# A change to a kernel

A Trainium2 kernel in Tile. Each change is traced through the code before it is run; then its result is given, and at the end why.

## The inputs

From the reference program:

~~~python
kernel_name = 'mk_sandwich_d1_jaxref_r4_0d2776'
~~~

The reference program's inputs, by name, type and shape:

~~~text
L0_attn_hidden_states: float32 [1, 2048, 1024]
L0_attn_Wq: float32 [1024, 1024]
L0_attn_Wk: float32 [1024, 1024]
L0_attn_Wv: float32 [1024, 1024]
L0_attn_Wo: float32 [1024, 1024]
L0_ffn_gate_codes: int32 [2752, 1024]
L0_ffn_gate_scales: float32 [2752, 16]
L0_ffn_up_codes: int32 [2752, 1024]
L0_ffn_up_scales: float32 [2752, 16]
L0_ffn_down_codes: int32 [1024, 2752]
L0_ffn_down_scales: float32 [1024, 43]
~~~

## The kernel

This version passes the check below. Parts that the changes do not touch are left out, as marked.

~~~python
from functools import partial
import numpy as np
import concourse.bass as bass
import concourse.tile as tile
from concourse import mybir
from concourse._compat import with_exitstack
from concourse.masks import make_identity
F32 = mybir.dt.float32
FR = mybir.dt.float32r
BF = mybir.dt.bfloat16
I32 = mybir.dt.int32
AF = mybir.ActivationFunctionType
ALU = mybir.AluOpType
AX = mybir.AxisListType
PSUM = bass.MemoryType.PSUM
DRAM = bass.MemoryType.DRAM
S = 2048
E = 1024
D = 64
W = 160
I = 2752
P = 128
KE = E // P
NT = S // P
NC = S // 512
NIT = 22
EPS = 1e-5
BESIDE = 12
EARLY = 1000
STEP = 4
STARTUP = 4
MOST = 16
X_TAGS = (("xc",) * 4, ("pa", "pa", "xc", "xc"), ("xc", "xc", "pa", "pa"), ("xc",) * 4)
LAG = 3
FILL = ((-12, 0), (14, 304), (130, 912), (290, 1520), (430, 2128), (438, 2128), (643, 2704))
MASK = -1.0e9
L0 = (0.30380719900131226, -1.0)
L2 = (0.1301555633544922, 0.2558603286743164)
L4 = (0.09966795146465302, 0.11423042416572571)
L6 = (0.09105003625154495, 0.09105003625154495)
L8 = (0.08134990185499191, 0.07958029955625534)
L10 = (0.0918029397726059, 0.06250642240047455)
L12 = (0.12190717458724976, -0.046918854117393494)
L14 = (0.2770431637763977, -0.9393021464347839)
def it_cols(it):
    return 256 if it < NIT - 1 else 128
@with_exitstack
def block_kernel(ctx, tc, x, wq, wk, wv, wo, gu_codes, gu_scales, d_codes, d_scales, cos_sin, out):
    nc = tc.nc
    V, A, G, T = nc.vector, nc.scalar, nc.gpsimd, nc.tensor
    load = nc.sync.dma_start
    const = ctx.enter_context(tc.tile_pool(name="const", bufs=1))
    small = ctx.enter_context(tc.tile_pool(name="small", bufs=4))
    dram = ctx.enter_context(tc.tile_pool(name="dram", bufs=1, space=DRAM))
    sb = ctx.enter_context(tc.tile_pool(name="sb", bufs=1))
    ps = ctx.enter_context(tc.tile_pool(name="ps", bufs=1, space=PSUM))
    SLOTS = {"hd": (7, 8), "w": (3, 8), "xc": (4, 8), "pa": (6, 8), "pb": (2, 4), "f4": (4, 4), "pw": (3, 4), "t2": (3, 2), "ol": (1, 2)}
    BANKS = {"F": 1, "S": 3, "T": 3, "O": 1}
    BANK_ORDER = ("F", "S", "S", "S", "T", "T", "T", "O")
    def f32(ap):
        return ap.bitcast(F32)
    def slot(tag, shape, dtype, name):
        assert int(np.prod(shape[1:])) * 4 <= SLOTS[tag][1] * 1024, (tag, shape)
        return sb.tile(shape, dtype, tag=tag, name=name, bufs=SLOTS[tag][0])
    def bank(tag, name="bk"):
        return ps.tile([P, 512], F32, tag=tag, name=name, bufs=BANKS[tag])
    turn = [0]
    def any_bank():
        turn[0] += 1
        return bank(BANK_ORDER[turn[0] % 8])
    made = slot("t2", [P, P], F32, "made")
    make_identity(nc, made)
    ident_r = const.tile([P, P], FR, name="ident_r")
    V.tensor_copy(ident_r, made)
    ident = f32(ident_r)
    masks = []
    for name, pattern, mult in (("mask_q", -1, 1), ("mask_k", 1, -1)):
        mf = slot("t2", [P, P], F32, "mask_f")
        G.memset(mf, 0.0)
        G.affine_select(out=mf, in_=mf, compare_op=ALU.is_ge, fill=MASK, base=0, pattern=[[pattern, P]], channel_multiplier=mult)
        masks.append(const.tile([P, P], FR, name=name))
        V.tensor_copy(masks[-1], mf)
    mask_q, mask_k = masks
    nhalf = const.tile([P, 1], F32, name="nhalf")
    G.memset(nhalf, -0.5)
    bias_of = {}
    for ab in (L2, L4, L6, L8, L10, L12, L14):
        bias_of[ab] = const.tile([P, 1], F32, tag=f"b{len(bias_of)}", name="bias")
        G.memset(bias_of[ab], ab[1])
# ... lines 90 to 95 stand in the diff
        T.matmul(o, lhsT=w[:, 1], rhs=xx[:, 0], start=False, stop=last)
        return r
# ... lines 98 to 104 stand in the diff
        mv = small.tile([P, 2], F32, tag="mv", name="mv")
        V.bn_aggr(mv, st.rearrange("p a b -> p (a b)"))
        ve = small.tile([P, 1], F32, tag="ve", name="ve")
# ... lines 108 to 116 stand in the diff
        A.activation(dst, src, AF.Identity, bias=stats[2], scale=stats[1])
    def transposed(row, parts):
        for g in range(0, KE, 4):
            pt = bank("T", "pt").rearrange("p (k n) -> p k n", k=4)
            for k in range(4):
                T.transpose(pt[:, k], row[:, (g + k) * P : (g + k + 1) * P], ident)
            for k in range(0, 4, 2):
                split(*parts((g + k) // 2), pt[:, k : k + 2])
    xd = [dram.tile([P, 4, 4, 2, 2, P], F32, tag=f"xd{c}", name=f"xd{c}") for c in range(NC)]
    yd = [dram.tile([P, E], F32, tag=f"yd{t}", name=f"yd{t}") for t in range(NT)]
    qs = [dram.tile([P, 2, S], F32, tag=f"qs{m}", name=f"qs{m}") for m in range(KE)]
    ks = [dram.tile([2, 2, D, S], F32, tag=f"ks{m}", name=f"ks{m}") for m in range(KE)]
    vs = [dram.tile([2, P, NT, P], F32, tag=f"vs{m}", name=f"vs{m}") for m in range(KE)]
    at = [dram.tile([D + 1, 2 * KE, 512], F32, tag=f"at{c}", name=f"at{c}") for c in range(NC)]
    rcp = [dram.tile([2 * KE, 512], F32, tag=f"rc{c}", name=f"rc{c}") for c in range(NC)]
    x1d = dram.tile([S, E], F32, tag="x1d", name="x1d")
    ind = [[dram.tile([P, 2, 2, 512], F32, tag=f"ind{g}_{k}", name=f"ind{g}_{k}") for k in range(NIT)] for g in range(2)]
    def load_w(n, m):
        wf = slot("f4", [P, KE, P], F32, "wf")
        load(wf, (wq, wk, wv)[n][:, m * P : (m + 1) * P].rearrange("(k p) n -> p k n", p=P))
        return wf
    def split_w(wf, tag):
        t = slot(tag, [P, 2, KE, P], FR, "w")
        for k in range(0, KE, STEP):
            src, hi, lo = wf[:, k : k + STEP], t[:, 0, k : k + STEP], t[:, 1, k : k + STEP]
# ... lines 142 to 163 stand in the diff
        load(tab, cos_sin[:, :, c * 512 : (c + 1) * 512])
        return tab
    GAP = object()
    def make_x(c, t, xt):
        for g in range(0, KE, 4):
            xs = slot("pw", [P, 2, 2, 2, P], FR, "xs")
            pt = bank("T", "pt").rearrange("p (k n) -> p k n", k=4)
            for k in range(4):
# ... lines 172 to 186 stand in the diff
                yield T.matmul(o, lhsT=w[k][:, 0], rhs=xx[1], start=False, stop=False)
                yield T.matmul(o, lhsT=w[k][:, 1], rhs=xx[0], start=False, stop=k == KE - 1)
            t1 = slot("t2", [P, 512], F32, "t1")
            if n == 0:
# ... lines 191 to 213 stand in the diff
        def values():
            pv = bank("T", "pv").rearrange("p (t n) -> p t n", t=4)
            for t in range(4):
                yield T.transpose(pv[:, t, :], t1[:, t * P : (t + 1) * P], ident)
            vo = slot("f4", [P, 2, 4, 2, D], FR, "vo")
# ... lines 219 to 229 stand in the diff
        tc.trace_state.cur_priority -= EARLY
        r = f(*args)
        tc.trace_state.cur_priority += EARLY
        return r
    xs = early(first_x)
    tab = load_tab(0)
    ws = {m: early(lambda m: [split_w(load_w(n, m), ("w", "pa")[m]) for n in range(3)], m) for m in range(2)}
    done = set()
    behind = ()
# ... lines 239 to 256 stand in the diff
        def line(ab):
            ln = slot("t2", [P, 512], F32, "ln")
            A.activation(ln, c8, AF.Identity, bias=bias_of[ab], scale=ab[0])
            return ln
        mp = slot("f4", [P, 2, 512], F32, "mp")
        m, p = mp[:, 0], mp[:, 1]
# ... lines 263 to 275 stand in the diff
        kk = 512 // w
        def columns_of(k0):
# ... lines 278 to 288 stand in the diff
        begin[h, J] = len(units)
        units += [(h, J, kb) for kb in range(4 * J + 4)]
    kv_of, q_of, pw_of, of = {}, {}, [], {}
    rings = {"ka": [3, 0, []], "kb": [2, 0, []]}
    v_room = []
    taken = {}
    def room(name, h, J):
        count, at_, tiles = rings[name]
        if at_ % 4 + J + 1 > 4:
            at_ += 4 - at_ % 4
        rings[name][1] = at_ + J + 1
        n = at_ // 4 % count
        if n == len(tiles):
            tiles.append(slot("hd", [P, S], FR, name))
            if name == "kb":
                G.memset(f32(tiles[n][:D]), 0.0)
                G.memset(f32(tiles[n][:1]), 1.0)
        b = at_ % 4
        used = range(at_ % (4 * count), at_ % (4 * count) + J + 1)
        assert all(taken.get((name, i), -99) <= step for i in used), (name, h, J, step)
        taken.update({(name, i): begin[h, J] + 4 * J + 4 for i in used})
        kv_of[name, h, J] = tiles[n][:, b * 512 : (b + J + 1) * 512]
        return kv_of[name, h, J]
    q_room = []
    def load_q(n, h, J):
        m, r, cs = h // 2, h % 2, slice(J * 512, J * 512 + 512)
        assert (m, J) in done, (h, J, step, spent)
        if n < 4 and n % 2 == 0:
            two = slot("pa", [P, 2, 2, 512], FR, "q")
            G.memset(f32(two[:D, :, 1]), 0.0)
            q_room.extend([two[:, 0], two[:, 1]])
        assert taken.get(n % 4, step) <= step
        taken[n % 4] = begin[h, J] + 4 * J + 4
        q = q_of[h, J] = q_room[n % 4]
        ka = room("ka", h, J)
        load(f32(ka), ks[m][r][:, :, : cs.stop].rearrange("a d s -> (a d) s"))
        load(f32(q[:D, 0]), qs[m][r * D : (r + 1) * D, 0, cs])
        load(f32(q[D:]), qs[m][r * D : (r + 1) * D, :, cs])
    def load_k(h, J):
        load(f32(room("kb", h, J)[D:]), ks[h // 2][h % 2, 0][:, : J * 512 + 512])
    def load_v(p, h, J, i):
        if p < 6 and p % 3 == 0:
            t = slot("hd", [P, 3, 4, W], FR, "va")
            G.memset(f32(t[:, :, :, P : P + 1]), 1.0)
            v_room.extend([t[:, j] for j in range(3)])
        assert taken.get(("va", p % 6), step) <= step, (p, h, J, i, step)
        taken["va", p % 6] = begin[h, J] + 4 * i + 4 + LAG + (J == 0)
        kv_of["va", h, J, i] = v_room[p % 6]
        load(f32(v_room[p % 6][:, :, :P]), vs[h // 2][h % 2][:, 4 * i : 4 * i + 4])
    tail = []
    def chain(mm):
        if tail:
# ... lines 341 to 347 stand in the diff
        diag = i == J
        s = bank("T", "mx")[:, : e - b]
        chain(T.matmul(s, lhsT=q[:, 0, j * P : (j + 1) * P], rhs=ka[:, b:e], start=True, stop=not diag))
        if diag:
            chain(T.matmul(s[:, e - b - P :], lhsT=ident_r, rhs=mask_q, start=False, stop=True))
        if (j, i) == (0, 0):
            mx_of[h, J] = small.tile([P, 4, 4], F32, tag="mxs", name="mxs")[:, :, : J + 1]
        mx = mx_of[h, J]
        V.tensor_reduce(mx[:, j, i : i + 1], s, AX.X, ALU.max, negate=True)
        if (j, i) == (3, J):
            nm = small.tile([P, 4], FR, tag="nm", name="nm")
            if J:
                V.tensor_reduce(nm, mx, AX.X, ALU.min)
            else:
                V.tensor_copy(nm, mx.rearrange("p a b -> p (a b)"))
            def row():
                r = bank("T", "row")
# ... lines 365 to 371 stand in the diff
    s_of = {}
    def probabilities(u, h, J, kb):
        q, ka, kb_ = q_of[h, J], kv_of["ka", h, J], kv_of["kb", h, J]
        cs, diag = columns_of(J, kb)
        ks_ = slice(kb * P, kb * P + P)
        s = bank("S", "s")
        chain(T.matmul(s[:, cs], lhsT=ka[:, ks_], rhs=q[:, 0, cs], start=True, stop=False))
        chain(T.matmul(s[:, cs], lhsT=kb_[:, ks_], rhs=q[:, 1, cs], start=False, stop=diag is None))
        if diag:
            chain(T.matmul(s[:, diag], lhsT=ident_r, rhs=mask_k, start=False, stop=True))
        A.activation(s[:, cs], s[:, cs], AF.Exp)
        s_of[u] = s
    def parts(u, h, J, kb):
        s, cs = s_of.pop(u), columns_of(J, kb)[0]
        if not pw_of:
            for _ in range(2):
                two = slot("pa", [P, 2, 2, 512], FR, "pw")
                pw_of.extend([two[:, 0], two[:, 1]])
        pw = pw_of[u % 4]
        split(pw[:, 0, cs], pw[:, 1, cs], s[:, cs])
    def weighted(u, h, J, kb):
        if kb == 0:
            of[h, J] = bank("O", "o")
        o, va, cs = of[h, J], kv_of["va", h, J, kb // 4][:, kb % 4], columns_of(J, kb)[0]
        pw = pw_of[u % 4]
        end = kb == 4 * J + 3
        chain(T.matmul(o[: D + 1, cs], lhsT=va[:, D : P + 1], rhs=pw[:, 0, cs], start=kb == 0, stop=False))
        chain(T.matmul(o[:D, cs], lhsT=va[:, :D], rhs=pw[:, 0, cs], start=False, stop=False))
        chain(T.matmul(o[: D + 1, cs], lhsT=va[:, D : P + 1], rhs=pw[:, 1, cs], start=False, stop=end))
        if not end:
# ... lines 402 to 425 stand in the diff
            load(f32(af[a * D : (a + 1) * D]), at[t // 4][:D, a::2, cs])
        rt = slot("pw", [P, KE, P], F32, "rt")
# ... lines 428 to 492 stand in the diff
                for _ in range(3):
# ... lines 494 to 509 stand in the diff
        work.setdefault(at_step, []).append((rank, len(work), f, args))
    pieces = 0
    for n, (h, J) in enumerate(order):
        b, nk = begin[h, J], 4 * J + 4
        at_ = b - nk - 8
        if n >= 4:
            at_ = max(at_, begin[order[n - 4]] + 4 * order[n - 4][1] + 4)
        put(at_, 0, load_q, n, h, J)
        put(b - 8, 0, load_k, h, J)
        for i in range(J + 1):
            put(b - 5 + 4 * i, 0, load_v, pieces, h, J, i)
            pieces += 1
        for a in range(nk):
            put(at_ + 4 + a * (b - 8 - at_) // nk, 2, maxima, h, J, a // (J + 1), a % (J + 1))
    for u, (h, J, kb) in enumerate(units):
        put(u, 1, probabilities, u, h, J, kb)
# ... lines 526 to 544 stand in the diff
                    if spent >= want:
                        break
                    mm = next(fill, GAP)
                    if mm is GAP:
                        break
                    chain(mm)
                    spent += 1
                if step < 20 or step % 3 == 0:
                    while (mm := next(beside, GAP)) is not GAP:
                        chain(mm)
# ... lines 555 to 562 stand in the diff
        for tag in tags:
            t = slot(tag, [P, 2, 2, 512], FR, "x2")
            x2t[c].append(t)
            x2[c] += [t[:, :, k] for k in range(2)]
    def fill_x2(t):
        if t not in early_y:
            load_y(t)
        y = early_y.pop(t)
        cs = slice(t % 4 * P, (t % 4 + 1) * P)
        transposed(y, lambda kp: [x2t[t // 4][kp][:, a, :, cs] for a in range(2)])
    def project_now(t, a2):
        for _ in project_out(t, a2, False):
            pass
    def gate_up(it, wt, w, c):
        g = any_bank()
        hl = slot("pb", [P, 2, 512], FR, "hl")
        def product(o, a):
            for k in range(KE):
                mm3(o, wt[k // 4][:, :, k % 4, a : a + P], x2[c][k], k == 0, k == KE - 1)
        product(g, 0)
        rows = P if w == 256 else D
        inter, hi = f32(hl[:rows, 1, :]), hl[:rows, 0, :]
        if w == 256:
            u = any_bank()
            product(u, P)
        else:
            u = f32(hi)
            A.copy(u, g[D:P, :])
        A.activation(inter, g[:rows], AF.Silu)
        V.tensor_tensor(inter, u, inter, ALU.mult)
        split(hi, hl[:rows, 1, :], inter)
        load(ind[c // 2][it][:rows, c % 2], f32(hl[:rows]))
    todo = [now]
    reciprocals(NC - 1)
    new_x2(0, ["hd"] * 4)
    new_x2(1, ["pa"] * 4)
    for t in range(4):
        fill_x2(t)
    ready = [attended(BESIDE)]
    gate_up(*todo[0], 0)
    for t in range(4, 8):
        fill_x2(t)
    now, steps = gate_up_weights(1)
    todo.append(now)
# ... lines 607 to 613 stand in the diff
        for t in range(4 * c, 4 * c + 4):
            fill_x2(t)
        gate_up(*todo[1], c - 2)
    for it in range(2):
        for c in (2, 3):
            gate_up(*todo[it], c)
    for it in range(1, NIT):
        if 1 < it < NIT - 2:
            for c in range(NC):
                gate_up(*todo[it], c)
# ... lines 624 to 631 stand in the diff
    WD_TAGS = (
        ["pa"] * 4 + ["w"] * 3 + ["pa"] + ["xc"] * 3,
        ["pa", "xc"] + ["pa"] * 4 + ["w"] * 3 + ["pa", "xc"],
    )
    LAST = 4
    SECOND = 16
    XT_TAGS = ["f4"] * 4 + ["pb"] * 2 + ["pw"] * 2
    wd = {}
    def down_weights(n, kt):
        ns = slice(n * 512, (n + 1) * 512)
        if kt % 2 == 0:
            t = slot(WD_TAGS[n][kt // 2], [P, 2, 2, 512], FR, "wd")
            wd[n, kt], wd[n, kt + 1] = t[:, :, 0], t[:, :, 1]
        t = wd[n, kt]
        rows = P if kt < NIT - 1 else D
        b1 = min(2 * kt + 1, 42)
        m = looked_up(
            d_codes[kt * P : kt * P + rows, ns], d_scales[2 * kt : 2 * kt + 1, ns], d_scales[b1 : b1 + 1, ns], rows
        )
        if rows == P:
            split(t[:, 0], t[:, 1], m)
        else:
            A.copy(t[:, 0], m)
            V.tensor_tensor(t[D:, 0], m[D:], f32(t[D:, 0]), ALU.subtract)
    def load_inter(g, kt):
        t = slot("hd", [P, 2, 2, 512], FR, "it")
        if kt < NIT - 1:
            load(f32(t), ind[g][kt])
        else:
            for a in range(2):
                load(f32(t[a * D : (a + 1) * D]), ind[g][kt][:D])
        return t
    def down(o, it_, w, tt, first, last):
        i = it_[:, tt // 4, :, tt % 4 * P : (tt % 4 + 1) * P]
        if not last:
            mm3(o, i, w, first, False)
        else:
            T.matmul(o, lhsT=i[:, 0], rhs=w[:, 0], start=False, stop=False)
            T.matmul(o, lhsT=i[:, 1], rhs=w[:, 0], start=False, stop=True)
    def keep(t, o, n):
        if t % 4 == 0:
            kept.setdefault(n, []).append(slot(("hd", "xc")[n], [P, 4, 512], F32, "kept"))
        return A.copy(kept[n][t // 4][:, t % 4], o)
    def finish(t, left, right):
        xt = slot(XT_TAGS[t % 8], [P, E], F32, "xt")
        load(xt, x1d[t * P : (t + 1) * P, :])
        _, rs, nb = ln_stats((left, right))
        for src, h in ((right, slice(512, E)), (left, slice(0, 512))):
            A.activation(xt[:, h], xt[:, h], AF.Identity, bias=nb)
            V.scalar_tensor_tensor(xt[:, h], src, rs, xt[:, h], ALU.mult, ALU.add)
            load(out[t * P : (t + 1) * P, h], xt[:, h])
    kept = {}
    last = None
    left = [(n, kt) for n in range(2) for kt in range(NIT)]
    def make(upto):
        while left and 2 * NIT - len(left) < upto:
            down_weights(*left.pop(0))
    for n in range(2):
        for g in range(2):
            os = [any_bank() for _ in range(8)]
            final = n == 1 and g == 1
            its = []
            for kt in range(NIT):
                if (n, g) == (0, 0):
                    make(kt + 1)
                elif (n, g) == (0, 1):
                    with tc.issue_after(last.ins):
                        make(NIT + min(4 + kt, SECOND))
                it_ = load_inter(g, kt)
                if final and kt >= NIT - LAST:
                    its.append(it_)
                    continue
                for tt in range(8):
                    down(os[tt], it_, wd[n, kt], tt, kt == 0, kt == NIT - 1)
            for tt in range(8):
                t = 8 * g + tt
                for i, it_ in enumerate(its):
                    kt = NIT - LAST + i
                    down(os[tt], it_, wd[n, kt], tt, False, kt == NIT - 1)
                if final:
                    finish(t, kept[0][t // 4][:, t % 4], os[tt])
                else:
                    last = keep(t, os[tt], n)
            if (n, g) == (0, 1):
                with tc.issue_after(last.ins):
                    make(2 * NIT)
# ... lines 718 to 720 left out
def _tables():
    a = (np.arange(0, D, 2, dtype=np.float32) / np.float32(D)).astype(np.float64)
    inv = np.float32(1.0) / (10000.0**a).astype(np.float32)
    ang = (np.arange(S, dtype=np.float32)[:, None] * inv[None, :]).astype(np.float64)
    rep = lambda f: np.ascontiguousarray(np.tile(np.repeat(f(ang).astype(np.float32), 2, axis=1).T, (2, 1)))
    return rep(np.cos), rep(np.sin)
def _gate_up(gate, up):
    parts = []
    for it in range(NIT):
        s = slice(it * P, min((it + 1) * P, I))
        parts.append(np.concatenate([gate[s], up[s]], axis=0))
    return parts
def kernel(**inputs):
    import concourse.bacc as bacc
    from concourse.bass_utils import run_bass_kernel_spmd
    g = {k[3:]: np.asarray(v) for k, v in inputs.items()}
    codes = _gate_up(g["ffn_gate_codes"], g["ffn_up_codes"])
    scales = _gate_up(g["ffn_gate_scales"], g["ffn_up_scales"])
    gu_codes = np.concatenate([c.T.reshape(KE, P, -1).transpose(1, 0, 2).reshape(P, -1) for c in codes], axis=1)
    gu_scales = np.concatenate([s.T.reshape(KE, 2, -1).transpose(1, 0, 2).reshape(2, -1) for s in scales], axis=1)
    arrays = {
        "x": g["attn_hidden_states"].reshape(S, E),
# ... lines 743 to 745 left out
        "wo": g["attn_Wo"],
        "gu_codes": gu_codes,
        "gu_scales": gu_scales,
        "d_codes": g["ffn_down_codes"].T,
        "d_scales": g["ffn_down_scales"].T,
# ... lines 751 to 754 left out
    args = [nc.dram_tensor(f"in_{k}", v.shape, mybir.dt.from_np(v.dtype), kind="ExternalInput").ap() for k, v in arrays.items()]
    out = nc.dram_tensor("out_0", (S, E), F32, kind="ExternalOutput").ap()
    with tile.TileContext(nc, schedule_with_timeline_sim=True) as tc:
        block_kernel(tc, *args, out)
    r = run_bass_kernel_spmd(nc, [{f"in_{k}": v for k, v in arrays.items()}], core_ids=[0])
    return r.results[0]["out_0"].reshape(1, S, E)
~~~

## The check

Each version is built for the chip and then run in the instruction-level simulator with its race detector on. The run must end, and the outputs must be finite and agree with the reference within bounds. A version can fail by a data race, a semaphore race, a deadlock, NaN or inf, wrong values, a read of memory that it has not written, or a refusal by the build. The simulator fills memory that was never written with NaN and refuses most reads of bytes that still belong to an earlier tile. Tile gives a tile its slot at its first write; tiles of one tag take their slots in the order in which the code first writes them, while other ready work may be reordered; a deadlock over slots is found when the kernel is built. The race detector takes semaphore waits and drains, with what follows from them, as order. Queue order serves between TensorE's matmuls and transposes, except in the row-tile case below; on another engine it does not order a compute instruction's write after an earlier compute instruction's read, whatever the distance. It also counts as data races, when nothing orders them, two engines on one PSUM bank and 32-partition quadrant, reads included; two matmuls from different row tiles of one tiling mode into one bank and quadrant; and two Pool instructions in which different Q7 cores both read or both write the same 16 partitions, the cores being counted from each operand's start partition. A wait on an engine's compute instruction covers its earlier compute instructions. Most reads of SBUF or PSUM bytes last written under another tensor's name are refused, padding included.

## Change 1, to the kernel above

~~~diff
--- before.py
+++ after.py
@@ -90,6 +90,22 @@
     def after(ins, other):
         dep = mybir.DependencyInfo(mybir.DependencyClass.NoSync, mybir.DependencyReason.DATA)
         tc.add_manual_dep(ins.ins, other.ins.name, dep, reason="pace")
+    later = []
+    pacing = []
+    def defer(n, f):
+        if pacing:
+            later.append((n, f))
+        else:
+            f()
+    newest = {}
+    def in_order(start):
+        traced = nc.cur_bb.bb.instructions
+        dep = mybir.DependencyInfo(mybir.DependencyClass.NoSync, mybir.DependencyReason.DATA)
+        for i in traced[start:]:
+            if i.engine in newest:
+                tc.add_manual_dep(i, newest[i.engine], dep, reason="order")
+            newest[i.engine] = i.name
+        return len(traced)
     def mm3(o, w, xx, first, last):
         r = T.matmul(o, lhsT=w[:, 0], rhs=xx[:, 0], start=first, stop=False)
         T.matmul(o, lhsT=w[:, 0], rhs=xx[:, 1], start=False, stop=False)
@@ -98,7 +114,7 @@
     def split(hi, lo, src):
         A.copy(hi, src)
         V.tensor_tensor(lo, src, f32(hi), ALU.subtract)
-    def ln_stats(row):
+    def ln_sums(row):
         st = small.tile([P, 2, 6], F32, tag="st", name="st")
         for i in range(2):
             V.bn_stats(st[:, i, :], row[i])
@@ -108,9 +124,13 @@
         V.tensor_scalar(ve, mv[:, 1:2], EPS, None, ALU.add)
         rs = small.tile([P, 1], F32, tag="rs", name="rs")
         G.tensor_tensor(rs, ve, nhalf, ALU.pow)
+        return mv, rs
+    def ln_shift(mv, rs):
         nb = small.tile([P, 1], F32, tag="nb", name="nb")
         V.tensor_scalar(nb, mv[:, 0:1], rs, -1.0, ALU.mult, ALU.mult)
         return mv[:, 0:1], rs, nb
+    def ln_stats(row):
+        return ln_shift(*ln_sums(row))
     def halves(row):
         return row[:, :512], row[:, 512:]
     def normalize(dst, src, stats):
@@ -142,22 +162,28 @@
             A.copy(hi, src)
             G.tensor_tensor(lo, src, f32(hi), ALU.subtract)
         return [t[:, :, k, :] for k in range(KE)]
-    def x_rows(r, tag):
+    def x_load(r, tag):
         xt = slot(tag, [P, E], F32, "xt")
         load(xt, x[r * P : (r + 1) * P, :])
-        mean, rs, _ = ln_stats(halves(xt))
-        V.tensor_scalar(xt, xt, mean, rs, ALU.subtract, ALU.mult)
+        return xt
+    def x_rows(r, tag):
+        xt = x_load(r, tag)
+        mv, rs = ln_sums(halves(xt))
+        V.tensor_scalar(xt, xt, mv[:, 0:1], rs, ALU.subtract, ALU.mult)
         return xt
     def first_x():
         tiles = [slot("xc", [P, 4, 2, 2, P], FR, "xc") for _ in range(4)]
         for t in range(4):
             transposed(x_rows(t, "hd"), lambda kp: (tiles[kp][:, t, 0], tiles[kp][:, t, 1]))
         return tiles
-    def load_x(c, kps):
-        tiles = []
-        for kp in kps:
-            tiles.append(slot(X_TAGS[c][kp], [P, 4, 2, 2, P], FR, "xc"))
-            load(f32(tiles[-1]), xd[c][:, kp])
+    def load_x(c, kps, pace):
+        tiles = [slot(X_TAGS[c][kp], [P, 4, 2, 2, P], FR, "xc") for kp in kps]
+        for n in range(4 * len(kps)):
+            f = partial(load, f32(tiles[n // 4][:, n % 4]), xd[c][:, kps[n // 4], n % 4])
+            if pace:
+                defer(1 + n // pace, f)
+            else:
+                f()
         return tiles
     def load_tab(c):
         tab = slot("pw", [P, 2, 512], F32, "tab")
@@ -172,15 +198,25 @@
                 yield T.transpose(pt[:, k], xt[:, (g + k) * P : (g + k + 1) * P], ident)
             for k in range(0, 4, 2):
                 split(xs[:, k // 2, 0], xs[:, k // 2, 1], pt[:, k : k + 2])
-            load(xd[c][:, g // 2 : g // 2 + 2, t], f32(xs))
+            defer(1, partial(load, xd[c][:, g // 2 : g // 2 + 2, t], f32(xs)))
             yield GAP
-    def qkv(m, c, ws, xs, tab, ramp=False, following=None, before=(), after_n=None):
+    def qkv(m, c, ws, xs, tab, ramp=False, at_start=None, at_end=None, before=()):
         cs = slice(c * 512, (c + 1) * 512)
+        def rotated(n, t1):
+            hl = slot("f4", [P, 2, 512], FR, "hl")
+            split(hl[:, 0, :], hl[:, 1, :], t1)
+            def store():
+                if n == 0:
+                    load(qs[m][:, :, cs], f32(hl))
+                else:
+                    for a in range(2):
+                        load(ks[m][a][:, :, cs].rearrange("a d s -> d a s"), f32(hl[a * D : (a + 1) * D]))
+            defer(1, store)
         for n in range(3):
+            o = bank("S" if ramp and n != 1 else "F", "qkv")
+            if at_start:
+                at_start(n)
             w = ws[n]
-            o = bank("S" if ramp and n != 1 else "F", "qkv")
-            if following:
-                wf = load_w(n, following[1])
             for k in range(KE):
                 xx = [xs[k // 2][:, :, a, k % 2, :] for a in range(2)]
                 yield T.matmul(o, lhsT=w[k][:, 0], rhs=xx[0], start=k == 0, stop=False)
@@ -191,23 +227,15 @@
                 A.activation(t1, o, AF.Copy, scale=0.125)
             else:
                 A.copy(t1, o)
-            if following:
-                following[0][n] = split_w(wf, following[2])
+            if at_end:
+                at_end(n)
             if n < 2:
                 sh = slot("t2", [P, 512], F32, "sh")
                 V.stream_shuffle(sh, t1, [i ^ 1 for i in range(32)])
                 V.tensor_tensor(t1, t1, tab[:, 0, :], ALU.mult)
                 G.tensor_tensor(sh, sh, tab[:, 1, :], ALU.mult)
                 G.tensor_tensor(t1, t1, sh, ALU.add)
-                hl = slot("f4", [P, 2, 512], FR, "hl")
-                split(hl[:, 0, :], hl[:, 1, :], t1)
-                if n == 0:
-                    load(qs[m][:, :, cs], f32(hl))
-                else:
-                    for a in range(2):
-                        load(ks[m][a][:, :, cs].rearrange("a d s -> d a s"), f32(hl[a * D : (a + 1) * D]))
-            if after_n:
-                after_n(n)
+                defer(2, partial(rotated, n, t1))
             yield GAP
             if n == 0:
                 yield from before
@@ -219,11 +247,13 @@
             src = pv.rearrange("p t (a d) -> p a t d", a=2)
             for a in range(2):
                 split(vo[:, a, :, 1], vo[:, a, :, 0], src[:, a])
-            load(
-                vs[m][:, :, 4 * c : 4 * c + 4].rearrange("a p t n -> p a (t n)"),
-                f32(vo.rearrange("p a t l d -> p a (t l d)")),
-            )
-            done.add((m, c))
+            def store():
+                load(
+                    vs[m][:, :, 4 * c : 4 * c + 4].rearrange("a p t n -> p a (t n)"),
+                    f32(vo.rearrange("p a t l d -> p a (t l d)")),
+                )
+                done.add((m, c))
+            defer(1, store)
             yield GAP
         return values()
     def early(f, *args):
@@ -239,18 +269,23 @@
     def startup():
         nonlocal behind
         for m in range(STARTUP):
-            ws[m + 2] = [None] * 3 if m + 2 <= STARTUP else None
-            following = ws[m + 2] and (ws[m + 2], m + 2, ("w", "pa", "w", "w")[m])
-            behind = yield from qkv(m, 0, ws[m], xs, tab, True, following, behind)
+            wf = {}
+            def at_start(n):
+                wf[n] = load_w(n, m + 2)
+            def at_end(n):
+                ws.setdefault(m + 2, [None] * 3)[n] = split_w(wf[n], ("w", "pa", "w", "w")[m])
+            hooks = (at_start, at_end) if m + 2 <= STARTUP else (None, None)
+            behind = yield from qkv(m, 0, ws[m], xs, tab, True, *hooks, behind)
     for _ in startup():
         pass
-    def looked_up(codes, s0, s1, rows, line0="ol"):
+    def look_up(codes, s0, s1, rows, line0="ol"):
         cs = slot("pw", [P, 2, 512], F32, "cs")
         c8, sc = cs[:, 0], cs[:, 1]
         for r in range(0, P, rows):
             load(c8[r : r + rows].bitcast(I32), codes)
         load(sc[:D], s0.partition_broadcast(D))
         load(sc[D:], s1.partition_broadcast(D))
+        yield
         l0 = slot(line0, [P, 512], F32, "l0")
         V.tensor_scalar(l0, c8.bitcast(I32), L0[0], L0[1], ALU.mult, ALU.add)
         V.tensor_scalar(c8, c8.bitcast(I32), 1.0, -8.0, ALU.mult, ALU.add)
@@ -263,13 +298,23 @@
         V.tensor_tensor(m, l0, line(L2), ALU.min)
         V.tensor_tensor(m, m, line(L4), ALU.min)
         V.scalar_tensor_tensor(m, line(L6), 0.0, m, ALU.min, ALU.min)
+        yield
         l8 = line(L8)
         V.tensor_tensor(p, l8, line(L10), ALU.max)
         V.tensor_tensor(p, p, line(L12), ALU.max)
         V.tensor_tensor(p, p, line(L14), ALU.max)
+        yield
         V.scalar_tensor_tensor(m, p, 0.0, m, ALU.max, ALU.add)
         V.tensor_tensor(m, m, sc, ALU.mult)
         return m
+    def whole(stages):
+        while True:
+            try:
+                next(stages)
+            except StopIteration as e:
+                return e.value
+    def looked_up(*args):
+        return whole(look_up(*args))
     def gate_up_weights(it, line0="ol"):
         w = it_cols(it)
         wt = [slot(tag, [P, 2, 4, w], FR, "wt") for tag in ("hd", "hd" if it % 2 else "pa")]
@@ -278,11 +323,11 @@
             n = kk * w
             off = it * KE * 256 + k0 * w
             t = wt[k0 // 4][:, :, k0 % 4 : k0 % 4 + kk, :]
-            m = looked_up(
+            m = yield from look_up(
                 gu_codes[:, off : off + n], gu_scales[0:1, off : off + n], gu_scales[1:2, off : off + n], P, line0
             )
             split(t[:, 0].rearrange("p k n -> p (k n)"), t[:, 1].rearrange("p k n -> p (k n)"), m)
-        return (it, wt, w), [partial(columns_of, k0) for k0 in range(0, KE, kk)]
+        return (it, wt, w), [columns_of(k0) for k0 in range(0, KE, kk)]
     order = [(h, J) for J in range(NC) for h in range(2 * KE)]
     units, begin = [], {}
     for h, J in order:
@@ -341,7 +386,7 @@
             after(mm, tail[-1])
         tail[:] = [mm]
         return mm
-    mx_of, later = {}, []
+    mx_of = {}
     def maxima(h, J, j, i):
         q, ka = q_of[h, J], kv_of["ka", h, J]
         b, e = i * 512, min(i * 512 + 512, (4 * J + j + 1) * P)
@@ -365,7 +410,7 @@
                 for jj in range(4):
                     chain(T.matmul(r[:1, jj * P : (jj + 1) * P], lhsT=nm[:, jj : jj + 1], rhs=ident_r, start=jj == 0, stop=jj == 3))
                 A.copy(q[:1, 1], r[:1])
-            later.append((3, row))
+            defer(3, row)
     def columns_of(J, kb):
         j0 = max(0, kb - 4 * J)
         return slice(j0 * P, 512), slice(j0 * P, j0 * P + P) if kb >= 4 * J else None
@@ -402,24 +447,32 @@
             return
         y = slot("ol", [D + 1, 512], F32, "yl")
         A.copy(y, o[: D + 1, :])
-        load(at[J][:, h], y)
-        done.add(("at", h, J))
-        if h == 2 * KE - 1 and J < NC - 1:
-            reciprocals(J)
+        def store():
+            load(at[J][:, h], y)
+            done.add(("at", h, J))
+            if h == 2 * KE - 1 and J < NC - 1:
+                reciprocals(J)
+        defer(1, store)
+    wof = {}
+    def load_wo(*rows):
+        for k in rows:
+            wof[k] = slot("f4", [P, E], F32, "wof")
+            load(wof[k], wo[k * P : (k + 1) * P, :])
     def prep_wo(k, tag):
-        wf = slot("f4", [P, E], F32, "wof")
-        load(wf, wo[k * P : (k + 1) * P, :])
         t = slot(tag, [P, 2, E], FR, "wo")
+        wf = wof.pop(k)
         A.copy(t[:, 0], wf)
         (V, G)[k % 2].tensor_tensor(t[:, 1], wf, f32(t[:, 0]), ALU.subtract)
-        return t[:, :, :512], t[:, :, 512:]
+        wot[k] = t[:, :, :512], t[:, :, 512:]
     wot = {}
     def reciprocals(J):
         r = small.tile([P, D], F32, tag="sums", name="sums", bufs=1)
         load(r, at[J][D].rearrange("h (a d) -> (h a) d", a=8))
-        V.reciprocal(r, r)
-        load(rcp[J].rearrange("h (a d) -> (h a) d", a=8), r)
-    def attended(t):
+        def invert():
+            V.reciprocal(r, r)
+            defer(1, lambda: load(rcp[J].rearrange("h (a d) -> (h a) d", a=8), r))
+        defer(4, invert)
+    def load_attended(t):
         af = slot("f4", [P, KE, P], FR, "af")
         cs = slice(t % 4 * P, (t % 4 + 1) * P)
         for a in range(2):
@@ -428,65 +481,99 @@
         for a in range(2):
             one = rcp[t // 4][:, cs].rearrange("(k a) n -> a k n", a=2)[a : a + 1]
             load(rt[a * D : (a + 1) * D], one.to_broadcast([D, KE, P]))
+        return af, rt, slot("f4", [P, KE, P], FR, "ah")
+    def divide(af, rt, hi):
         V.tensor_tensor(rt, f32(af), rt, ALU.mult)
-        hi = slot("f4", [P, KE, P], FR, "ah")
-        split(hi, af, rt)
-        return hi, af
-    def project(t, y, a2, beside):
-        for n in range(2):
-            o = bank("FT"[n] if beside else "FSS"[(2 * t + n) % 3], "pj")
-            for k in range(KE):
-                yield T.matmul(o, lhsT=a2[0][:, k], rhs=wot[k][n][:, 0], start=k == 0, stop=False)
-                yield T.matmul(o, lhsT=a2[0][:, k], rhs=wot[k][n][:, 1], start=False, stop=False)
-                yield T.matmul(o, lhsT=a2[1][:, k], rhs=wot[k][n][:, 0], start=False, stop=k == KE - 1)
-            A.copy(y[:, n * 512 : (n + 1) * 512], o)
-            yield GAP
+        defer(1, lambda: split(hi, af, rt))
+    def attended(t):
+        a = load_attended(t)
+        divide(*a)
+        return a[2], a[0]
+    def project(t, y, a2, n, beside):
+        o = bank("FT"[n] if beside else "FSS"[(2 * t + n) % 3], "pj")
+        for k in range(KE):
+            yield T.matmul(o, lhsT=a2[0][:, k], rhs=wot[k][n][:, 0], start=k == 0, stop=False)
+            yield T.matmul(o, lhsT=a2[0][:, k], rhs=wot[k][n][:, 1], start=False, stop=False)
+            yield T.matmul(o, lhsT=a2[1][:, k], rhs=wot[k][n][:, 0], start=False, stop=k == KE - 1)
+        A.copy(y[:, n * 512 : (n + 1) * 512], o)
+        yield GAP
     def residual(t, y, xt):
         rows = slice(t * P, (t + 1) * P)
-        load(xt, x[rows, :])
-        normalize(y, y, ln_stats(halves(y)))
-        G.tensor_tensor(xt, xt, y, ALU.add)
-        load(x1d[rows, :], xt)
-        normalize(y, xt, ln_stats(halves(xt)))
-    def project_out(t, a2, beside):
+        sums = ln_sums(halves(y))
+        def add():
+            normalize(y, y, ln_shift(*sums))
+            defer(1, lambda: G.tensor_tensor(xt, xt, y, ALU.add))
+            defer(3, again)
+        def again():
+            load(x1d[rows, :], xt)
+            two = ln_sums(halves(xt))
+            defer(1, lambda: normalize(y, xt, ln_shift(*two)))
+            defer(2, lambda: load(yd[t], y))
+        defer(1, add)
+    def project_out(t, a2, beside, between=None):
         y = slot("pb", [P, E], F32, "y")
-        yield from project(t, y, a2, beside)
-        residual(t, y, slot("pb", [P, E], F32, "x1"))
-        load(yd[t], y)
+        yield from project(t, y, a2, 0, beside)
+        xt = slot("pw" if beside else "pb", [P, E], F32, "x1")
+        load(xt, x[t * P : (t + 1) * P, :])
+        if between:
+            between()
+        yield from project(t, y, a2, 1, beside)
+        residual(t, y, xt)
     groups = [(m, c) for c in range(NC) for m in range(KE)]
     def other_x():
         tiles = [(c, t) for c in range(1, NC) for t in range(4)]
-        ready = [x_rows(4, "pb")]
-        for n, (c, t) in enumerate(tiles):
-            ready += [x_rows(4 * i + j, "pb") for i, j in tiles[n + 1 : n + 2]]
+        nxt = x_load(4, "pb")
+        for n in range(-1, len(tiles)):
+            xt = nxt
+            if n + 1 < len(tiles) and n >= 0:
+                c, t = tiles[n + 1]
+                nxt = x_load(4 * c + t, "pb")
+            if n >= 0:
+                c, t = tiles[n]
+                while c > 1 and (0, c - 1) not in done:
+                    yield GAP
+                yield from make_x(c, t, xt)
+                if t == 3:
+                    defer(1, partial(done.add, ("x", c)))
             yield GAP
-            while c > 1 and (0, c - 1) not in done:
+            if n + 1 < len(tiles):
+                mv, rs = ln_sums(halves(nxt))
                 yield GAP
-            yield from make_x(c, t, ready.pop(0))
-            if t == 3:
-                done.add(("x", c))
+                V.tensor_scalar(nxt, nxt, mv[:, 0:1], rs, ALU.subtract, ALU.mult)
     def rest():
         xs_, tab_, w, values, ahead = xs, tab, ws[STARTUP], behind, []
+        wfs = {}
+        def load_ahead(q):
+            if q < 3 * len(groups) and q not in wfs:
+                wfs[q] = load_w(q % 3, groups[q // 3][0])
+        load_ahead(3 * STARTUP + 3)
         for g in range(STARTUP, len(groups)):
             m, c = groups[g]
+            last = g + 1 == len(groups)
             if m == 0:
                 while ("x", c) not in done:
                     yield GAP
-                xs_ = [*ahead, *load_x(c, range(len(ahead), 4))]
+                xs_ = [*ahead, *load_x(c, range(len(ahead), 4), 0)]
                 tab_, ahead = load_tab(c), []
                 for _ in range(2):
                     yield GAP
-            if m == KE - 2 and ("x", c + 1) in done:
-                ahead = load_x(c + 1, range(2))
+            if m >= KE - 2 and ("x", c + 1) in done and not ahead:
+                ahead = load_x(c + 1, range(2), 1 if m == KE - 2 else 2)
             if g == len(groups) - 2:
-                wot[0] = prep_wo(0, "pa")
+                load_wo(0)
+            if last:
+                prep_wo(0, "pa")
+                load_wo(1, 2, 3)
             following = [None] * 3
-            last = g + 1 == len(groups)
-            def wo_after(n):
-                wot[n + 1] = prep_wo(n + 1, "w")
-            one = qkv(
-                m, c, w, xs_, tab_, False, None if last else (following, groups[g + 1][0], "w"), values, wo_after if last else None
-            )
+            def at_start(n):
+                load_ahead(3 * g + n + 4)
+            def at_end(n):
+                if last:
+                    prep_wo(n + 1, "w")
+                    load_wo(n + 4)
+                else:
+                    following[n] = split_w(wfs.pop(3 * g + n + 3), "w")
+            one = qkv(m, c, w, xs_, tab_, False, at_start, at_end, values)
             if m == 0:
                 for _ in range(12):
                     yield next(one)
@@ -494,16 +581,21 @@
                     yield GAP
             values = yield from one
             w = following
-        for k in range(4, KE):
-            wot[k] = prep_wo(k, "xc")
+        prep_wo(4, "xc")
+        load_wo(7)
         yield from values
+        nxt = load_attended(0)
+        for k in range(5, KE):
+            yield GAP
+            prep_wo(k, "xc")
         assert all(("at", h, J) in done for h in range(2 * KE) for J in range(BESIDE // 4))
-        ready = [attended(0)]
-        for _ in range(8):
+        yield GAP
+        divide(*nxt)
+        for _ in range(3):
             yield GAP
         for t in range(BESIDE):
-            ready += [attended(i) for i in range(t + 1, min(t + 2, BESIDE))]
-            yield from project_out(t, ready.pop(0), True)
+            now, nxt = nxt, t + 1 < BESIDE and load_attended(t + 1)
+            yield from project_out(t, (now[2], now[0]), True, nxt and partial(divide, *nxt))
     step = spent = 0
     work = {}
     def put(at_step, rank, f, *args):
@@ -526,19 +618,23 @@
         put(u, 5, parts, u, h, J, kb)
         put(u + LAG + (kb == 0), 4, weighted, u, h, J, kb)
     now, first_steps = gate_up_weights(0, "t2")
-    for i, make in enumerate(first_steps):
-        put(612 + 5 * i, 5, make)
+    for i, stages in enumerate(first_steps):
+        for j, at_ in enumerate((0, 4, 6, 8)):
+            put(604 + 8 * i + at_, 5, next, stages, None)
     early_y = {}
     def load_y(t):
         early_y[t] = slot("pw", [P, E], F32, "y")
         load(early_y[t], yd[t])
     put(634, 5, load_y, 0)
     fill, beside = rest(), other_x()
+    traced = len(nc.cur_bb.bb.instructions)
+    pacing.append(True)
     for step in range(min(work), max(work) + 8):
         want = np.interp(step, *zip(*FILL))
-        for n, f in [e for e in later if e[0] <= 1]:
+        due = [f for n, f in later if n <= 1]
+        later[:] = [(n - 1, f) for n, f in later if n > 1]
+        for f in due:
             f()
-        later[:] = [(n - 1, f) for n, f in later if n > 1]
         for rank in range(6):
             if rank == 3:
                 for _ in range(MOST):
@@ -555,8 +651,13 @@
             for e in work.get(step, ()):
                 if e[0] == rank:
                     e[2](*e[3])
+        traced = in_order(traced)
     for _ in fill:
         pass
+    pacing.clear()
+    for _, f in later:
+        f()
+    later.clear()
     x2, x2t = {}, {}
     def new_x2(c, tags):
         x2t[c], x2[c] = [], []
@@ -607,7 +708,7 @@
     for t in range(BESIDE, NT):
         ready += [attended(i) for i in range(t + 1, min(t + 2, NT))]
         project_now(t, ready.pop(0))
-        steps[t - BESIDE]()
+        whole(steps[t - BESIDE])
     gate_up(*todo[0], 1)
     for c, tags in ((2, ["w"] * 3 + ["pa"]), (3, ["xc"] * 4)):
         new_x2(c, tags)
@@ -624,8 +725,8 @@
         if it + 1 < NIT:
             now, steps = gate_up_weights(it + 1)
             todo.append(now)
-            for step in steps:
-                step()
+            for stages in steps:
+                whole(stages)
     for c in (1, 0, 2, 3):
         for it in todo[NIT - 2 :]:
             gate_up(*it, c)
~~~

### Trace

1. Hunks in order.
   - `defer`, `pacing`, `newest` and `in_order` are new. `in_order` adds a NoSync edge from each traced instruction to the previous one on its engine.
   - `ln_stats` splits into `ln_sums` and `ln_shift` (small tags `st`, `mv`, `ve`, `rs`, `nb`).
   - `x_load` is split off from `x_rows`. `load_x` loads per quarter tile with pacing (`xc`, `pa`).
   - The `make_x` store is deferred. `qkv` gets the hooks `at_start`/`at_end`, and the `rotated`, q, k and v stores are deferred (`f4`, `t2`).
   - `look_up` becomes a generator with three yields (`pw`, `t2`/`ol`, `f4`).
   - `row`, the `at` store and `reciprocals` are deferred.
   - `load_wo`/`prep_wo` split (`f4`, `w`, `pa`, `xc`), as do `load_attended`/`divide`.
   - `project` works per half. `residual` is staged, with `x1` in `pw` while paced.
   - `other_x`, `rest`, the driver loop and the drain at the end are rewritten.

2. Python names. `next(stages, None)` is put at offsets 0, 4, 6 and 8. `look_up` yields three times, so the fourth call runs the final multiply and `split`. The later users call `whole(...)`, which returns the `StopIteration` value. In `startup`, the hooks close over `m` and are called only during that `m`'s own `qkv`. `ws.setdefault(m + 2, ...)` fills ws[2], ws[3] and ws[4] for m = 0, 1, 2. ws[4] is what `rest` takes.

3. Does the drain lose or reorder work? `for _ in fill: pass` runs with `pacing` still set, so residual(11) sits in `later`. After `pacing.clear()`, each `f()` runs its nested `defer` at once: normalize, add, `load(x1d)`, second sums, normalize, `load(yd)`. That is data order, and nothing is appended during the iteration.

4. Deferred writes against traced reads. The xd store is deferred by 1, and `partial(done.add, ("x", c))` is deferred later still, so `load_x` is traced after the store. `ahead` at m = 6 spreads 8 loads over 8 steps, and a whole group m = 7 lies before use. At m = 7 the pace of 2 ends within 4 steps. Even at the fastest fill (304 matmuls in 26 steps) a group of 72 takes more than 6 steps. The tiles are therefore written before they are read.

5. Do the `done` asserts hold? `other_x` now takes 4 turns per tile, so chunk 1 ends after about 18 turns, near step 6. Its group is due at step 14. Chunks 2 and 3 need about 48 steps each from about 22 and 137, and are due at 130 and 290. The tightest kind, load_q for J=1 m=0, is at step 48 against a store near 30; m=7 is at about 160 against about 138. The asserts hold.

6. Strict engine order makes slots delicate. A first write hangs if the slot it needs is released only by something behind it on its own engine, directly or through others. `t2` has 3. At the end of n = 0 the live tiles are the previous t1(2), t1(0) and `sh`. `rotated` follows 2 steps later and the values run before n = 1 ends. It fits.

7. `f4` has 4, in the qkv phase up to `load_wo(0)`: two `wf`, one `hl`, one `vo`. In the last group: three `wof` plus `vo`, and `rotated` may come before the deferred `vo` store. `hl` then waits on ACT, while the store is on the sync queue and its data is already written. It releases the slot, so no cycle forms.

8. `f4` beside gate_up(0). Matmul count before project: 28·72 + 29·4 = 2132. Want(s) = 2128 + 576(s−438)/205. Project 9's last matmul is count 2612. Want(610) = 2611.28, so it is issued in step 610, rank 3. `mp` for i = 0 is first written at step 608, rank 5, while af9, ah9, af10 and ah10 are live. That is a fifth tile. Is it a deadlock?

9. V halts at that write. ACT halts at `line(L6)`, since `t2` holds l0, L2 and L4. PE must reach step 610 rank 3 without them.
   - Maxima run one per step over 604..619. Steps 609 and 610 each take a T bank whose reduction is behind the halted write, and project 9 holds the third T bank. T has 3, and mx608 was reduced at rank 2 before the halt. It fits exactly.
   - S: probabilities 609 and 610 need two banks. parts(608) was put first in rank 5.
   - weighted(606) at step 609 uses parts from step 606. weighted(607) comes at rank 4, after the needed matmul.

   PE therefore gets through and frees af9 and ah9.

10. The next windows. `load_attended(11)` is traced at 612: mp0, af10, ah10, af11 make four. mp1 at 616 makes four. Project 10's half ends at 619, `divide` is at 620 and `split` writes ah11 at 621, after mp1 ended at 620. mp2 at 624 is a fifth until count 2660 in step 627. The maxima ended at 619, `row` is at 622, and S needs 625, 626 and 627 (three banks, 624 released). weighted(624), which needs O, is at 628. PE passes again. mp3 at 632 sees only af11 and ah11.

11. `pw` has 3. At 612: x1(9) (until 617), rt(11), cs(1). At 620: x1(10), rt(11), and cs(1) then cs(2), with the final stage put before the next stage 0. At 634: cs(3) and early_y, with x1(10) last used as step 634 begins. x1(11) comes at 637. It fits.

12. `hd` has 7, all held by ka (3), kb (2) and va (2). The `wt` first write is at 612. Head 61's ka tile is last read at 607 and is free. `pa`: q 2, pw 2, wo 1, wt 1 = 6 of 6. `xc` for wo4..7 is written after the last x reads. `pb`: y(t) and y(t+1), or xt and nxt.

13. Operand legality. The Pool operands stay in SBUF. PSUM is still read by ACT and V only. `load_x` slices dim 1 of an SBUF tile with matching xd shapes [P, 2, 2, P]. The NoSync edges take away no waits, since Tile still derives them from data. The edges point backward in trace order, so they form no cycle by themselves.

14. Weighing. Data order holds everywhere traced. The one real hazard is a build-time slot deadlock at steps 608 and 624. It closes by exact counts of T (3) and S (3) banks: `BANKS = {"F": 1, "S": 3, "T": 3, "O": 1}`. These counts leave some doubt. The forecast is a pass, with deadlock as the main alternative.

Verdict before the run: it passes the check (chance of passing: 73 in 100).

### Result

The version passed the check.

## Why change 1 passed

A near version read memory that it had not written, or went out of bounds:

~~~text
RuntimeError: Attempt to read data for sbuf tensor xc_1956 (id: 225) accessed memory that's potentially conflicting with
  - w_575 (line 64, id: 78)
~~~

From that version to this one:

~~~diff
--- before.py
+++ after.py
@@ -177,9 +177,12 @@
             transposed(x_rows(t, "hd"), lambda kp: (tiles[kp][:, t, 0], tiles[kp][:, t, 1]))
         return tiles
-    def load_x(c, kps):
+    def load_x(c, kps, pace):
         tiles = [slot(X_TAGS[c][kp], [P, 4, 2, 2, P], FR, "xc") for kp in kps]
-        for n, (kp, xc) in enumerate(zip(kps, tiles)):
-            for t in range(4):
-                defer(1 + 4 * n + t if kp < 2 else n, partial(load, f32(xc[:, t]), xd[c][:, kp, t]))
+        for n in range(4 * len(kps)):
+            f = partial(load, f32(tiles[n // 4][:, n % 4]), xd[c][:, kps[n // 4], n % 4])
+            if pace:
+                defer(1 + n // pace, f)
+            else:
+                f()
         return tiles
     def load_tab(c):
@@ -551,10 +554,10 @@
                 while ("x", c) not in done:
                     yield GAP
-                xs_ = [*ahead, *load_x(c, range(len(ahead), 4))]
+                xs_ = [*ahead, *load_x(c, range(len(ahead), 4), 0)]
                 tab_, ahead = load_tab(c), []
                 for _ in range(2):
                     yield GAP
-            if m == KE - 2 and ("x", c + 1) in done:
-                ahead = load_x(c + 1, range(2))
+            if m >= KE - 2 and ("x", c + 1) in done and not ahead:
+                ahead = load_x(c + 1, range(2), 1 if m == KE - 2 else 2)
             if g == len(groups) - 2:
                 load_wo(0)
~~~

The easiest place to break is the start of a chunk in `rest()`, where matmuls of `m == 0` read `xs_` that deferred loads should have written.

In the near version, `ahead` was tried only at `m == KE - 2`. For chunk 1 that check falls at step 4, while `("x", 1)` is done at step 5. So `ahead` stays empty and `load_x(c, range(0, 4))` runs at `m == 0`. There `kp < 2` gave delays `1 + 4 * n + t`, up to 4 steps for tile 0 and 5 to 8 for tile 1. Only two `GAP`s precede the first 12 matmuls, which read both tiles, so reads were traced before their loads. `X_TAGS[1]` puts those two tiles in `pa`, where startup kept a `w` tile. That fits `xc_1956` against `w_575`; the exact pairing is likely, since the message gives no chunk.

Here `load_x(..., 0)` issues every missing load at once, before any matmul of the group. `if m >= KE - 2 and ... and not ahead` also lets chunk 1 prefetch at `m == 7`, at step 11. Its delays of 1 to 4 end before the use at step 20.

The deciding rule comes from the code and the message: Tile orders by traced accesses, so a load traced after a read cannot feed it.

On a chip. No chip run of this version is shown, and a pass in the simulator leaves that open.

The trace in hindsight. The forecast was right. Step 4 decided it: the paced loads end within 4 steps, and a group of 72 matmuls takes more than 6. It did not name the unpaced `load_x(..., 0)` for tiles not prefetched, nor that chunk 1 reaches the `m == 7` path.

Step 5 is false in "The tightest kind, load_q for J=1 m=0, is at step 48": `max(at_, begin[order[n - 4]] + 4 * order[n - 4][1] + 4)` gives 48 + 0 + 4 = 52. Its start steps "about 22 and 137" for chunks 2 and 3, and its "store near 30", are too early. `other_x` waits for `(0, c - 1)` in `done`, and that store follows the values traced inside the next group, at counts 304 + 76 + 28 = 408 and 912 + 76 + 28 = 1016, so near steps 35 and 158. About 48 steps from there still end before 130 and 290, and 35 is before 52, so the asserts hold.

The build's success settles the `f4` slot doubt of steps 8 to 10 for this schedule.

To carry over. When a change defers loads by steps, check every path to the call, including the one where the prefetch did not happen, and compare the longest delay with the step at which the first reader is traced.
